# A change to a kernel

A Trainium2 kernel in raw Bass. Each change is traced through the code before it is run; then its result is given, and at the end why.

## The kernel

This version passes the check below. Parts that the changes do not touch are left out, as marked.

~~~python
from contextlib import ExitStack
import concourse.bass as bass
from concourse import mybir
F32 = mybir.dt.float32
BF16 = mybir.dt.bfloat16
ALU = mybir.AluOpType
ACT = mybir.ActivationFunctionType
AX = mybir.AxisListType
P = 128
LEVELS = 3
MAX_LEVELS = 2
BANK = 512
EPS = 1e-5
NEG = 1000000.0
PAIRS = [(0, 0), (1, 0), (2, 0), (0, 1), (1, 1), (0, 2)]
Q_RUNS = [(0, 0, 3), (3, 0, 2), (5, 0, 1)]
K_RUNS = [(0, 0, 3), (3, 1, 2), (5, 2, 1)]
MAX_ROW = 96
ROWS = MAX_ROW + MAX_LEVELS
HALF = 64
RING = 4
LAG = 11
V_RING = 6
DMA = 16
class Batch:
    def __init__(self, c):
        self.c = c
    def __add__(self, n):
        return Batch(self.c + n)
    def times(self, f, extra=0):
        return f * self.c + extra
    def uses(self, f, extra=0, ring=2):
        return f * (self.c // ring) + extra
    @property
    def index(self):
        return self.c
    def slot(self, ring=2):
        return self.c % ring
def reached(eng, semaphore, b, per_batch, extra=0):
    if b.times(per_batch, extra) > 0:
        eng.wait_ge(semaphore, b.times(per_batch, extra))
class Chain:
    def __init__(self, eng, sem):
        self.eng, self.sem, self.n = eng, sem, 0
    def mark(self, instruction):
        instruction.then_inc(self.sem, 1)
        self.n += 1
        return self.n
    def passed(self, mark):
        self.eng.wait_ge(self.sem, mark)
    def __call__(self, instruction):
        self.passed(self.mark(instruction))
def flamingo_kernel(nc, x, ctx_in, mask, g_xattn, g_ffn, Wq, bq, Wk, bk, Wv, bv, W_gate, W_qkv, out):
    B, T, C = x.shape
    H = W_gate.shape[0]
    DX = T // H
    DF = C // H
    PT = C // P
    GROUPS = 4
    HP = H // 2
    NP = len(PAIRS)
    MAX_X = NP * (DX + 1)
    ROWS_X = MAX_X + MAX_LEVELS
    assert T == P and C == PT * P and ROWS_X <= HALF and NP * DF == MAX_ROW
    assert P // GROUPS >= 2 * DX + 2 and H == GROUPS * GROUPS
    XATTN_SCALE = float(DX) ** -0.5
    FFN_SCALE = float(DF) ** -0.5
    pairs = nc.dram_tensor("pairs", (B, 2, NP, DX, 2, HP, C), BF16).ap()
    aug_pairs = nc.dram_tensor("aug_pairs", (B, 2, NP, C), BF16).ap()
    qf_levels = nc.dram_tensor("qf_levels", (B, LEVELS, DF, H, T), BF16).ap()
    with ExitStack() as stack:
        def sb(name, shape, dt=F32):
            return stack.enter_context(nc.sbuf_tensor(name, shape, dt))
        def sem(name):
            return stack.enter_context(nc.semaphore(name))
        psum = stack.enter_context(nc.psum_tensor("psum", [P, 8, BANK], F32))
        BANK_PV, BANK_A, BANK_B, BANK_C = 4, 5, 6, 7
        bank_max = [0, BANK_A, BANK_B]
        BANK_D = 1
        def bank_max_f(b, n):
            return BANK_D if b.c >= 1 and n % 2 else 0
        def bank_outputs(b):
            return BANK_PV if b.c == B - 1 else BANK_D
        def bank_back(b):
            return BANK_B if b.c == B - 1 else BANK_D
# ... lines 86 to 110 left out
        xs = sb("xs", [P, B, C])
# ... lines 112 to 145 left out
        gate_sum = sb("gate_sum", [P, 2])
# ... lines 147 to 151 left out
        kf_rows = sb("kf_rows", [P, ROWS], BF16)
        vf_cols = sb("vf_cols", [P, RING, P // GROUPS])
        kf_stack = sb("kf_stack", [ROWS, RING, T], BF16)
        neg_max_f = sb("neg_max_f", [P, H])
        maxf_levels = sb("maxf_levels", [P, MAX_LEVELS * H], BF16)
        maxf_rows = sb("maxf_rows", [MAX_LEVELS * H, P], BF16)
        probs_f = sb("probs_f", [P, 2, H * T])
        pvf_out = sb("pvf_out", [P, BANK])
        recip_f = sb("recip_f", [P, H])
        y_f = sb("y_f", [P, C])
        S = {}
        for name in (
            "weights_in bias_in gates_in bv_in maskrow_in mask_in qkv_in "
            "const_ready pool_chain dve_chain fill_ready ones_in causal_ready w_transposed w_copied "
            "wf_transposed wf_copied "
            "bias_ordered bias_mm bias_copied tanh_done aug_ready maskT_mm maskcol_ready aug_written vcols_zero vcols_ready "
            "norm_stats rstd_ready xn_ready qk_mm v_mm qk_copied v_added qk_masked qk_high qk_resid qk_mid qk_low v_ready "
            "scores_max max_taken max_split maxT_mm maxT_copied scores_exp exp_done pv_done pv_copied "
            "outT_mm attn_normed attnT_mm x_updated "
            "f_stats f_rstd f_xn f_xnT_mm f_xnT f_kg_mm f_v_mm f_q_mm f_logit_in f_logit f_gate_e f_k_selected f_v_selected f_q_copied f_q_high f_q_resid f_q_mid "
            "f_q_low f_kT_in f_kT_mm f_kT f_scores_max f_max_taken f_max_split f_maxT_mm f_maxT_copied f_scores_exp "
            "f_exp_done f_masked f_pv_done f_pv_copied f_outT_mm f_y_ready f_out_ready"
        ).split():
            S[name] = sem(name)
        in_loaded = [sem(f"in_loaded{i}") for i in range(RING)]
        x_loaded = [sem(f"x_loaded{i}") for i in range(2 * RING)]
        levels_out = [sem(f"levels_out{i}") for i in range(2)]
        stack_in = [sem(f"stack_in{i}") for i in range(RING)]
        max_in = [sem(f"max_in{i}") for i in range(2)]
        f_levels_out = [sem(f"f_levels_out{i}") for i in range(2)]
        f_stack_in = [sem(f"f_stack_in{i}") for i in range(2)]
        f_max_in = [sem(f"f_max_in{i}") for i in range(2)]
        out_written = sem("out_written")
        MAX_COLS = MAX_LEVELS * HP * PT
        LEVEL_DMAS = len(Q_RUNS) + len(K_RUNS)
        STACK_DMAS = 2 + 4
        def schedule(cross_step, causal_step):
            for s in range(-4, B + 2):
                cross_step(Batch(s))
            for s in range(1, B + 1):
                causal_step(Batch(s))
        def entering(s):
            return [s + 4] if live(s + 4) else []
        JOIN = B + 1
        def place(s, h):
            return s.c - JOIN, h
        def moments_due(s):
            if s.c == -4:
                return [Batch(1), Batch(2)]
            return [s + 6] if live(s + 6) else []
        K_AHEAD = 6
        K_COL, G_COL, V_COL = C, 2 * C, 2 * C + H
        FFN_WEIGHTS = 4
        def ffn_weights_due(s):
            return s.c - FFN_WEIGHTS if 0 <= s.c - FFN_WEIGHTS < 4 else None
        def live(b):
            return 0 <= b.c < B
        def lagged(s, n, lag, per_batch):
            return (s + -1, n - lag + per_batch) if n < lag else (s, n - lag)
        def write_k_levels(eng, b):
            for pair, level, n in K_RUNS:
                eng.dma_start(pairs[b.index][1, pair:pair + n].rearrange("n d r h c -> (d r h) n c"),
                              qk_levels[:, b.slot(), 1, level:level + 1, :].to_broadcast([P, n, C]))\
                    .then_inc(levels_out[b.slot()], DMA)
        block = stack.enter_context(nc.Block())
        @block.sync
        def _(sp):
            def load_x(b):
                sp.dma_start(xs[:, b, :], x[b]).then_inc(x_loaded[b % (2 * RING)], DMA)
            load_x(0)
            sp.dma_start(ctx[:, 0, :], ctx_in[0]).then_inc(in_loaded[0], DMA)
# ... lines 223 to 250 left out
            def write_levels(b):
                if not live(b):
                    return
                sp.wait_ge(S["qk_low"], b.times(1, 1))
                for pair, level, n in Q_RUNS:
                    sp.dma_start(pairs[b.index][0, pair:pair + n].rearrange("n d r h c -> (d r h) n c"),
                                 qk_levels[:, b.slot(), 0, level:level + n, :]).then_inc(levels_out[b.slot()], DMA)
                if b.c > 0:
                    write_k_levels(sp, b)
# ... lines 260 to 308 left out
            def write_f_levels(b):
                if not live(b):
                    return
                sp.wait_ge(S["f_q_low"], b.times(1, 1))
                for t in range(PT):
                    n = DF // PT
                    sp.dma_start(qf_levels[b.index][:, t * n:(t + 1) * n].rearrange("l d h c -> (d h) l c"),
                                 qf_lev[:, :, t * T:(t + 1) * T]).then_inc(f_levels_out[b.slot()], DMA)
            def load_f_stack(b):
                if not live(b):
                    return
                sp.wait_ge(f_levels_out[b.slot()], b.uses(PT * DMA, PT * DMA))
                for pair, level, n in Q_RUNS:
                    sp.dma_start(qf_stack[pair * DF:(pair + n) * DF, b.slot(RING), :, :],
                                 qf_levels[b.index][level:level + n].rearrange("l d h c -> (l d) h c"))\
                        .then_inc(f_stack_in[b.slot()], DMA)
            def load_f_max(b):
                if not live(b):
                    return
                sp.wait_ge(S["f_maxT_copied"], b.times(1, 1))
                sp.dma_start(qf_stack[MAX_ROW:ROWS, b.slot(RING), :, :], maxf_rows[:, :])\
                    .then_inc(f_max_in[b.slot()], DMA)
            def store(b):
                if not live(b):
                    return
                sp.wait_ge(S["f_out_ready"], b.times(1, 1))
                sp.dma_start(out[b.index], xs[:, b.index, :]).then_inc(out_written, DMA)
            def causal_step(s):
                load_f_stack(s + 2)
                load_f_max(s + 1)
                write_f_levels(s + 3)
                store(s + -1)
# ... lines 341 to 347 left out
        def _(pool):
# ... lines 349 to 355 left out
            def inverse_std(r, mv, ready, signal, b):
                pool.wait_ge(ready, b.times(1, 1))
                chain(nc.gpsimd.tensor_scalar(r, mv[:, 1:2], EPS, None, ALU.add))
                nc.gpsimd.tensor_tensor(r, r, half_power[:, :], ALU.pow).then_inc(signal, 1)
# ... lines 360 to 420 left out
            def causal_step(s):
                before, new, new2 = s + -1, s + 3, s + 4
                def mask_probs(b, n):
                    pool.wait_ge(S["f_exp_done"], b.times(4, n + 1))
                    part = probs_f[:, b.slot(), n * BANK:(n + 1) * BANK]
                    nc.gpsimd.affine_select(out=part, in_=part, compare_op=ALU.is_ge, fill=0.0, base=0,
                                            pattern=[[0, GROUPS], [1, T]], channel_multiplier=-1)\
                        .then_inc(S["f_masked"], 1)
                if live(s):
                    for n in range(4):
                        mask_probs(s, n)
                if live(new):
                    pool.wait_ge(S["f_q_high"], new.times(1, 1))
                    nc.gpsimd.tensor_tensor(qf_rest[:, :], qf_f[:, :], qf_lev[:, 0, :], ALU.subtract)\
                        .then_inc(S["f_q_resid"], 1)
                if live(new2):
                    inverse_std(rstd_f[:, :], meanvar_f, S["f_stats"], S["f_rstd"], new2)
                if live(new):
                    pool.wait_ge(S["f_q_mid"], new.times(1, 1))
                    nc.gpsimd.tensor_tensor(qf_lev[:, 2, :], qf_rest[:, :], qf_lev[:, 1, :], ALU.subtract)\
                        .then_inc(S["f_q_low"], 1)
                if live(before):
                    pool.wait_ge(S["f_y_ready"], before.times(1, 1))
                    nc.gpsimd.tensor_tensor(xs[:, before.index, :], y_f[:, :], xs[:, before.index, :], ALU.add)\
                        .then_inc(S["f_out_ready"], 1)
            schedule(cross_step, causal_step)
        @block.tensor
        def _(pe):
            mm = nc.tensor.matmul
            pe.wait_ge(S["weights_in"], 3 * DMA)
            pe.wait_ge(S["const_ready"], 2)
            for n in range(3):
                last = nc.tensor.transpose(psum[:, BANK_A, n * P:(n + 1) * P], w_rows[:, n, :], ident[:, :])
            last.then_inc(S["w_transposed"], 1)
            pe.wait_ge(S["bias_ordered"], 2)
            for n in range(2):
                last = mm(psum[:, BANK_B, n:n + 1], bias_perm[0:1, n, :], ones_row[0:1, 0:1], start=True, stop=True)
            last.then_inc(S["bias_mm"], 1)
            pe.wait_ge(S["w_copied"], 3)
            def turn_mask():
                pe.wait_ge(S["maskrow_in"], DMA)
                nc.tensor.transpose(psum[:, bank_max[0], 0:B * PT], mask_rows[:, :], ident[0:B * PT, 0:B * PT])\
                    .then_inc(S["maskT_mm"], 1)
            def project_k(b, turned):
                if live(turned):
                    pe.wait_ge(S["maxT_copied"], turned.times(1, 1))
                pe.wait_ge(in_loaded[b.slot(RING)], b.uses(2 * DMA, 2 * DMA, RING))
                reached(pe, S["v_added"], b, 1)
                mm(psum[:, BANK_C, C:2 * C], wT[:, 1, :], ctx[:, b.slot(RING), :], start=True, stop=True)\
                    .then_inc(S["qk_mm"], 1)
            def project_q(b, turned):
                pe.wait_ge(S["xn_ready"], b.times(1, 1))
                if turned:
                    pe.wait_ge(S["maxT_copied"], turned.times(1, 1))
                if b.c >= K_AHEAD:
                    pe.wait_ge(S["qk_copied"], b.times(2, 1))
                mm(psum[:, BANK_C, 0:C], wT[:, 0, :], xn[:, :], start=True, stop=True).then_inc(S["qk_mm"], 1)
            def project_v(b):
                pe.wait_ge(S["qk_copied"], b.times(2, 2))
                for t in range(PT):
                    last = mm(psum[:, BANK_C, t * P:(t + 1) * P], ctx[:, b.slot(RING), t * P:(t + 1) * P], wT[:, 2, :],
                              start=True, stop=True)
                last.then_inc(S["v_mm"], 1)
            def max_free(b, h):
                if h == 0:
                    pe.wait_ge(stack_in[b.slot(RING)], b.uses(STACK_DMAS * DMA, STACK_DMAS * DMA, RING))
                reached(pe, S["max_taken"], b, H, h + 1 - len(bank_max))
            def max_scores(b, h, t):
                first = h % 2 * HALF
                last = mm(psum[:, bank_max[b.times(H, h) % len(bank_max)], t * C:(t + 1) * C],
                          stacks[first:first + MAX_X, b.slot(RING), 0, h // 2, t * P:(t + 1) * P],
                          stacks[first:first + MAX_X, b.slot(RING), 1, h // 2, :], start=True, stop=True)
                if t == PT - 1:
                    last.then_inc(S["scores_max"], 1)
# ... lines 495 to 504 left out
            def exp_free(b, h):
                if h == 0:
                    if b.c == 0:
                        pe.wait_ge(S["ones_in"], 2 * DMA)
                    pe.wait_ge(max_in[b.slot()], b.uses(2 * DMA, 2 * DMA))
                reached(pe, S["exp_done"], b, H, h - 1)
            def exp_scores(b, h, t):
                first = h % 2 * HALF
                last = mm(psum[:, bank_exp[h % 2], t * C:(t + 1) * C],
                          stacks[first:first + ROWS_X, b.slot(RING), 1, h // 2, t * P:(t + 1) * P],
                          stacks[first:first + ROWS_X, b.slot(RING), 0, h // 2, :], start=True, stop=True)
                if t == PT - 1:
                    last.then_inc(S["scores_exp"], 1)
# ... lines 518 to 532 left out
            def turn_outputs(b):
                reached(pe, S["x_updated"], b, 1)
                pe.wait_ge(S["pv_copied"], b.times(1, 1))
                for t in range(PT):
                    for r in range(2):
                        n = t * 2 + r
                        last = nc.tensor.transpose(psum[:, bank_outputs(b), n * P:(n + 1) * P],
                                                   pv_out[:, r * C + t * P:r * C + (t + 1) * P], ident[:, :])
                last.then_inc(S["outT_mm"], 1)
            def turn_back(b):
                pe.wait_ge(S["attn_normed"], b.times(1, 1))
                if b.c == B - 1:
                    pe.wait_ge(S["f_xnT"], 4)
                for t in range(PT):
                    last = nc.tensor.transpose(psum[:, bank_back(b), t * P:(t + 1) * P], attn_t[:, t, :], ident[:, :])
                last.then_inc(S["attnT_mm"], 1)
# ... lines 549 to 641 left out
            def bank_turn_x(b):
                return BANK_C if b.c == 0 else BANK_B
            def f_turn_x(b):
                pe.wait_ge(S["f_xn"], b.times(1, 1))
                if b.c == 0:
                    pe.wait_ge(S["maxT_copied"], B - 1)
                for c in range(PT):
                    last = nc.tensor.transpose(psum[:, bank_turn_x(b), c * T:(c + 1) * T], xn_f[:, c * P:(c + 1) * P], ident[:, :])
                last.then_inc(S["f_xnT_mm"], 1)
            def f_project_kg(b):
                reached(pe, S["f_k_selected"], b, 1)
                pe.wait_ge(S["f_xnT"], b.times(1, 1))
                for c in range(PT):
                    last = mm(psum[:, BANK_A, 0:C + H], xnT[:, c, :], wfT[:, c, K_COL:K_COL + C + H],
                              start=(c == 0), stop=(c == PT - 1))
                last.then_inc(S["f_kg_mm"], 1)
            def f_project_v(b):
                pe.wait_ge(S["f_q_copied"], b.times(1, 1))
                for c in range(PT):
                    last = mm(psum[:, BANK_C, C:2 * C], xnT[:, c, :], wfT[:, c, V_COL:V_COL + C],
                              start=(c == 0), stop=(c == PT - 1))
                last.then_inc(S["f_v_mm"], 1)
            def f_project_q(b):
                pe.wait_ge(S["f_xnT"], b.times(1, 1))
                reached(pe, S["f_v_selected"], b, 1)
                if b.c < 2:
                    pe.wait_ge(S["maxT_copied"], B - 1 + b.c)
                for t in range(PT):
                    for c in range(PT):
                        last = mm(psum[:, BANK_C, t * T:(t + 1) * T], wfT[:, c, t * P:(t + 1) * P], xnT[:, c, :],
                                  start=(c == 0), stop=(c == PT - 1))
                last.then_inc(S["f_q_mm"], 1)
            def f_turn_k(b):
                pe.wait_ge(S["f_kT_in"], b.times(1, 1))
                if b.c == 1:
                    pe.wait_ge(S["f_maxT_copied"], 1)
                nc.tensor.transpose(psum[0:ROWS, bank_max_f(b, 0), 0:T // 2].bitcast(BF16), kf_rows[:, :],
                                    ident_bf[:, :]).then_inc(S["f_kT_mm"], 1)
            def f_max_scores(b, n):
                if n == 0:
                    pe.wait_ge(S["f_kT"], b.times(1, 1))
                    pe.wait_ge(f_stack_in[b.slot()], b.uses(len(Q_RUNS) * DMA, len(Q_RUNS) * DMA))
                if n == (0 if b.c < 1 else 1):
                    reached(pe, S["f_maxT_copied"], b, 1)
                    if b.c == 1:
                        pe.wait_ge(S["x_updated"], B - 1)
                reached(pe, S["f_max_taken"], b, 4, n if b.c < 1 else n - 1)
                bank = bank_max_f(b, n)
                mm(psum[:, bank, :].rearrange("p (h t) -> p h t", h=GROUPS), ident_bf[:, :],
                   causal_bf[:, :].unsqueeze(1).to_broadcast([P, GROUPS, T]), start=True, stop=False,
                   skip_group_check=True)
                for j in range(GROUPS):
                    last = mm(psum[:, bank, j * T:(j + 1) * T],
                              qf_stack[0:MAX_ROW, b.slot(RING), GROUPS * n + j, :],
                              kf_stack[0:MAX_ROW, b.slot(RING), :], start=False, stop=(j == GROUPS - 1),
                              skip_group_check=True)
                last.then_inc(S["f_scores_max"], 1)
            def f_turn_max(b):
                pe.wait_ge(S["f_max_split"], b.times(1, 1))
                nc.tensor.transpose(psum[0:MAX_LEVELS * H, bank_max_f(b, 1), 0:P // 2].bitcast(BF16), maxf_levels[:, :],
                                    ident_bf[:, :]).then_inc(S["f_maxT_mm"], 1)
            def f_exp_scores(b, n):
                if n == 0:
                    pe.wait_ge(f_max_in[b.slot()], b.uses(DMA, DMA))
                reached(pe, S["f_exp_done"], b, 4, n - 1)
                mm(psum[:, bank_exp[n % 2], :], kf_stack[:, b.slot(RING), :],
                   qf_stack[:, b.slot(RING), GROUPS * n:GROUPS * (n + 1), :], start=True, stop=True)\
                    .then_inc(S["f_scores_exp"], 1)
            def f_value_product(b):
                pe.wait_ge(S["f_masked"], b.times(4, 4))
                if b.c == 0:
                    pe.wait_ge(S["attn_normed"], B)
                for n in range(GROUPS):
                    last = mm(psum[32 * n:32 * (n + 1), BANK_PV, :], vf_cols[:, b.slot(RING), :],
                              probs_f[:, b.slot(), n * BANK:(n + 1) * BANK], start=True, stop=True)
                last.then_inc(S["f_pv_done"], 1)
            def f_turn_outputs(b):
                pe.wait_ge(S["f_pv_copied"], b.times(1, 1))
                for j in range(GROUPS):
                    last = nc.tensor.transpose(psum[:, BANK_B, j * P:(j + 1) * P], pvf_out[:, j * T:(j + 1) * T],
                                               ident[:, :])
                last.then_inc(S["f_outT_mm"], 1)
            def f_units(s):
                before, nxt, new = s + -1, s + 1, s + 3
                for n in range(4):
                    if live(s):
                        f_exp_scores(s, n)
                    if live(nxt):
                        f_max_scores(nxt, n)
                    if n == 0 and s.c == 0:
                        turn_outputs(Batch(B - 1))
                    if n == 2 and live(new):
                        f_turn_x(new)
            def f_after_units(s):
                before, nxt, nxt2, new = s + -1, s + 1, s + 2, s + 3
                if live(new):
                    f_project_q(new)
                if live(before):
                    if not live(new):
                        reached(pe, S["f_y_ready"], before, 1)
                    f_turn_outputs(before)
                if live(nxt):
                    f_turn_max(nxt)
                if live(s):
                    f_value_product(s)
                if live(new):
                    f_project_kg(new)
                if live(nxt2):
                    f_turn_k(nxt2)
                if live(new):
                    f_project_v(new)
            def causal_step(s):
                f_units(s)
                f_after_units(s)
            schedule(cross_step, causal_step)
        @block.scalar
        def _(act):
            def copy(dst, src, bias=0.0, scale=1.0, function=ACT.Copy):
                return nc.scalar.activation(dst, src, function, bias=bias, scale=scale)
            for n, w in enumerate((Wq, Wk, Wv)):
                act.dma_start(w_rows[:, n, :], w).then_inc(S["weights_in"], DMA)
            for n, v in enumerate((bq, bk)):
                act.dma_start(bias_rows[:, n, :], v.rearrange("(a n) -> a n", a=1)).then_inc(S["bias_in"], DMA)
            act.wait_ge(S["bias_in"], 2 * DMA)
            for n, scale in enumerate((XATTN_SCALE, 1.0)):
                copy(bias_perm[:, n, :].rearrange("a (d r h) -> a d r h", r=2, h=HP),
                     bias_rows[:, n, :].rearrange("a (h r d) -> a d r h", r=2, d=DX), scale=scale).then_inc(S["bias_ordered"], 1)
            act.wait_ge(S["bias_mm"], 1)
            for n in range(2):
                copy(bias_col[:, n:n + 1], psum[:, BANK_B, n:n + 1]).then_inc(S["bias_copied"], 1)
            def cross_step(s):
                before = s + -1
                def copy_max(b):
                    act.wait_ge(S["maxT_mm"], b.times(1, 1))
                    if b.c >= 1:
                        last = b + -1
                        act.wait_ge(max_in[last.slot()], last.uses(2 * DMA, 2 * DMA))
                    copy(max_rows[:, :], psum[0:MAX_LEVELS * H * PT, BANK_C, 0:P // 2].bitcast(BF16))\
                        .then_inc(S["maxT_copied"], 1)
# ... lines 781 to 796 left out
                def copy_projection(b, n):
                    if b.c == 0 and n == 1:
                        act.wait_ge(S["bias_copied"], 2)
                    act.wait_ge(S["qk_mm"], b.times(2, 2 if b.c < K_AHEAD else 2 - n))
                    if n == 1:
                        reached(act, S["qk_masked"], b, 1)
                    copy(qk_raw[:, n, :], psum[:, BANK_C, n * C:(n + 1) * C], bias=bias_col[:, n:n + 1],
                         function=ACT.Identity).then_inc(S["qk_copied"], 1)
                for h in range(H):
                    b, e = lagged(s, h, LAG, H)
                    quad, j = divmod(e, GROUPS)
                    if h == 15 and live(before):
                        act.wait_ge(S["pv_done"], before.times(4, 4))
                        copy(pv_out[:, :], psum[:, BANK_PV, :]).then_inc(S["pv_copied"], 1)
                    if live(b):
                        act.wait_ge(S["scores_exp"], b.times(H, e + 1))
# ... lines 813 to 820 left out
                    for new in entering(s):
# ... lines 822 to 826 left out
                        if n in (0, 1):
                            if n == 0:
# ... lines 829 to 831 left out
                                act.wait_ge(S["qk_masked"], new.times(1, 1))
                            copy(qk_levels[:, new.slot(), n, 0, :], qk_f[:, n, :]).then_inc(S["qk_high"], 1)
                        n = h - 12
                        if n in (0, 1):
                            if n == 0:
                                act.wait_ge(S["qk_resid"], new.times(1, 1))
                            copy(qk_levels[:, new.slot(), n, 1, :], qk_rest[:, n, :]).then_inc(S["qk_mid"], 1)
                    if h == 0 and K_AHEAD <= s.c + 4 < B:
                        copy_projection(s + 4, 1)
# ... lines 841 to 843 left out
                    if h == 7 and s.c == -4:
                        act.wait_ge(S["maskT_mm"], 1)
                        copy(mask_col[:, :], psum[:, bank_max[0], 0:B * PT]).then_inc(S["maskcol_ready"], 1)
                    if h == 15 and s.c == -3:
                        act.wait_ge(S["gates_in"], 2 * DMA)
# ... lines 849 to 886 left out
            def f_weigh_heads(b):
                act.wait_ge(S["f_logit"], b.times(1, 1))
                nc.scalar.activation(gate_e[:, :], neg_logit[:, :], ACT.Exp, bias=top_neg[:, 0:1], scale=-1.0,
                                     accum_out=gate_sum[:, 0:1]).then_inc(S["f_gate_e"], 1)
            def f_copy_x(b):
                act.wait_ge(S["f_xnT_mm"], b.times(1, 1))
                copy(xnT[:, :, :], psum[:, BANK_C if b.c == 0 else BANK_B, 0:PT * T].rearrange("p (c t) -> p c t", c=PT))\
                    .then_inc(S["f_xnT"], 1)
            def f_copy_q(b):
                act.wait_ge(S["f_q_mm"], b.times(1, 1))
                reached(act, S["f_q_low"], b, 1)
                copy(qf_f[:, :], psum[:, BANK_C, 0:PT * T]).then_inc(S["f_q_copied"], 1)
            def f_copy_logit(b):
                act.wait_ge(S["f_kg_mm"], b.times(1, 1))
                copy(neg_logit[:, :], psum[:, BANK_A, C:C + H], scale=-1.0).then_inc(S["f_logit_in"], 1)
            def f_high_q(b):
                act.wait_ge(S["f_q_copied"], b.times(1, 1))
                if b.c >= 1:
                    last = b + -1
                    act.wait_ge(f_levels_out[last.slot()], last.uses(PT * DMA, PT * DMA))
                copy(qf_lev[:, 0, :], qf_f[:, :]).then_inc(S["f_q_high"], 1)
            def f_mid_q(b):
                act.wait_ge(S["f_q_resid"], b.times(1, 1))
                copy(qf_lev[:, 1, :], qf_rest[:, :]).then_inc(S["f_q_mid"], 1)
            def f_copy_max(b):
                act.wait_ge(S["f_maxT_mm"], b.times(1, 1))
                if b.c >= 1:
                    last = b + -1
                    act.wait_ge(f_max_in[last.slot()], last.uses(DMA, DMA))
                copy(maxf_rows[:, :], psum[0:MAX_LEVELS * H, bank_max_f(b, 1), 0:P // 2].bitcast(BF16))\
                    .then_inc(S["f_maxT_copied"], 1)
            def f_copy_values(b):
                act.wait_ge(S["f_pv_done"], b.times(1, 1))
                copy(pvf_out[:, :], psum[:, BANK_PV, :]).then_inc(S["f_pv_copied"], 1)
            def f_copy_k(b):
                act.wait_ge(S["f_kT_mm"], b.times(1, 1))
                copy(kf_stack[:, b.slot(RING), :], psum[0:ROWS, bank_max_f(b, 0), 0:T // 2].bitcast(BF16))\
                    .then_inc(S["f_kT"], 1)
            def causal_step(s):
                before, nxt, nxt2, new = s + -1, s + 1, s + 2, s + 3
                if live(nxt2):
                    f_weigh_heads(nxt2)
                for n in range(4):
                    if n == 3 and live(new):
                        f_copy_x(new)
                    if live(s):
                        act.wait_ge(S["f_scores_exp"], s.times(4, n + 1))
                        nc.scalar.activation(probs_f[:, s.slot(), n * BANK:(n + 1) * BANK], psum[:, bank_exp[n % 2], :],
                                             ACT.Exp).then_inc(S["f_exp_done"], 1)
                if live(new):
                    f_copy_q(new)
                if live(nxt):
                    f_copy_max(nxt)
                if live(new):
                    f_high_q(new)
                if live(s):
                    f_copy_values(s)
                if live(new):
                    f_mid_q(new)
                    f_copy_logit(new)
                if live(nxt2):
                    f_copy_k(nxt2)
            schedule(cross_step, causal_step)
        @block.vector
        def _(dve):
            chain = Chain(dve, S["dve_chain"])
            v = nc.vector
            v.memset(v_cols[:, 0], 0.0).then_inc(S["vcols_zero"], 1)
            def copy_weights():
                dve.wait_ge(S["w_transposed"], 1)
                v.tensor_scalar(wT[:, 0, :].rearrange("p (d r h) -> p h r d", r=2, h=HP),
                                psum[:, BANK_A, 0:P].rearrange("p (h r d) -> p h r d", r=2, h=HP),
                                XATTN_SCALE, None, ALU.mult).then_inc(S["w_copied"], 1)
                v.tensor_copy(wT[:, 1, :].rearrange("p (d r h) -> p h r d", r=2, h=HP),
                              psum[:, BANK_A, P:2 * P].rearrange("p (h r d) -> p h r d", r=2, h=HP)).then_inc(S["w_copied"], 1)
                v.tensor_copy(wT[:, 2, :], psum[:, BANK_A, 2 * P:3 * P]).then_inc(S["w_copied"], 1)
            def split_mask():
                dve.wait_ge(S["mask_in"], DMA)
# ... lines 965 to 971 left out
            def split_max(part, neg, levels, signal, mark):
                if part == 0:
                    return chain.mark(v.tensor_copy(levels[0], neg))
                chain.passed(mark)
                v.tensor_tensor(levels[1], neg, levels[0], ALU.subtract).then_inc(signal, 1)
            def moments(part, b, st, mv, signal, mark=None):
                if part == 0:
                    return chain.mark(v.bn_stats(st, xs[:, b.index, :]))
                chain.passed(mark)
                v.bn_aggr(mv, st).then_inc(signal, 1)
            def normalise(b, dst, mv, r, signal):
                v.tensor_scalar(dst[:, :], xs[:, b.index, :], mv[:, 0:1], r, ALU.subtract, ALU.mult)\
                    .then_inc(signal, 1)
            def normalise_outputs(part, b, mark=None):
                rows = psum[:, bank_outputs(b), :].rearrange("p (g j x) -> p g j x", g=2 * PT, j=GROUPS)
                if part == 0:
# ... lines 988 to 1002 left out
            def cross_step(s):
                out_b, nxt = s + -2, s + 1
                split = stat = norm = None
                def split_part(part, mark):
                    return split_max(part, neg_max[:, s.slot()], [max_levels[:, :, l, :] for l in range(MAX_LEVELS)],
                                     S["max_split"], mark)
                def moments_part(part, b, mark=None):
                    i = b.slot(RING)
                    if part == 0:
                        dve.wait_ge(x_loaded[b.slot(2 * RING)], b.uses(DMA, DMA, 2 * RING))
                    return moments(part, b, stats[:, i, :], meanvar[:, i, :], S["norm_stats"], mark)
# ... lines 1014 to 1021 left out
                for h in range(H):
                    if live(nxt):
                        dve.wait_ge(S["scores_max"], nxt.times(H, h + 1))
                        v.tensor_reduce(out=neg_max[:, nxt.slot(), h % 2, h // 2 * PT:(h // 2 + 1) * PT],
                                        in_=psum[:, bank_max[nxt.times(H, h) % len(bank_max)], :]
# ... lines 1027 to 1097 left out
                    if h == 9 and live(out_b):
                        dve.wait_ge(S["attnT_mm"], out_b.times(1, 1))
                        v.tensor_tensor(xs[:, out_b.index, :], psum[:, bank_back(out_b), 0:C], xs[:, out_b.index, :], ALU.add)\
                            .then_inc(S["x_updated"], 1)
            def lay_out_k(part, mark):
# ... lines 1103 to 1112 left out
                v.tensor_tensor(k_rows[:, 5, :], kf_rest[:, 0, :], k_rows[:, 3, :], ALU.subtract).then_inc(S["f_kT_in"], 1)
            def finish(part, b, mark=None):
                rows = psum[:, BANK_B, :].rearrange("p (j g x) -> p j g x", j=GROUPS, g=GROUPS)
                if part == 0:
                    dve.wait_ge(S["f_outT_mm"], b.times(1, 1))
                    return chain.mark(v.reciprocal(recip_f[:, :].rearrange("p (j g) -> p j g", j=GROUPS), rows[:, :, :, DF]))
                reached(dve, S["f_out_ready"], b, 1)
                chain.passed(mark)
                v.tensor_tensor(y_f[:, :].rearrange("p (g j d) -> p j g d", g=GROUPS, j=GROUPS), rows[:, :, :, 0:DF],
                                recip_f[:, :].rearrange("p (j g) -> p j g", j=GROUPS).unsqueeze(3)
                                .to_broadcast([P, GROUPS, GROUPS, DF]), ALU.mult).then_inc(S["f_y_ready"], 1)
            class Causal:
                def __init__(self, s):
                    self.before, self.nxt, self.nxt2, self.new, self.new2 = s + -1, s + 1, s + 2, s + 3, s + 4
                    self.head = self.recip = self.gate = self.value = None
                def reduce_max(self, n):
                    nxt = self.nxt
                    if live(nxt):
                        dve.wait_ge(S["f_scores_max"], nxt.times(4, n + 1))
                        v.tensor_reduce(out=neg_max_f[:, n * GROUPS:(n + 1) * GROUPS],
                                        in_=psum[:, bank_max_f(nxt, n), :]
                                        .rearrange("p (h t) -> p h t", h=GROUPS), op=ALU.max, axis=AX.X, negate=True)\
                            .then_inc(S["f_max_taken"], 1)
                def split_part(self, part, mark=None):
                    if live(self.nxt):
                        return split_max(part, neg_max_f[:, :],
                                         [maxf_levels[:, l * H:(l + 1) * H] for l in range(MAX_LEVELS)],
                                         S["f_max_split"], mark)
                def moments_next(self):
                    new2 = self.new2
                    if live(new2):
                        if new2.c == 0:
                            dve.wait_ge(S["causal_ready"], 1)
                        stat = moments(0, new2, stats_f[:, :], meanvar_f[:, :], S["f_stats"])
                        moments(1, new2, stats_f[:, :], meanvar_f[:, :], S["f_stats"], stat)
                def normalise_new(self):
                    new = self.new
                    if live(new):
                        reached(dve, S["f_xnT_mm"], new, 1)
                        dve.wait_ge(S["f_rstd"], new.times(1, 1))
                        normalise(new, xn_f, meanvar_f, rstd_f[:, :], S["f_xn"])
                def top_logit(self):
                    nxt2 = self.nxt2
                    if live(nxt2):
                        dve.wait_ge(S["f_logit_in"], nxt2.times(1, 1))
                        v.tensor_reduce(out=top_neg[:, 0:1], in_=neg_logit[:, :], op=ALU.min, axis=AX.X)\
                            .then_inc(S["f_logit"], 1)
                def rank_top(self):
                    nxt2 = self.nxt2
                    if live(nxt2):
                        dve.wait_ge(S["f_logit"], nxt2.times(1, 1))
                        head = chain.mark(v.scalar_tensor_tensor(rank[:, :], neg_logit[:, :], top_neg[:, 0:1],
                                                                 first_head[:, :], ALU.is_le, ALU.mult))
                        chain.passed(head)
                        self.head = chain.mark(v.tensor_reduce(out=rank_top[:, :], in_=rank[:, :], op=ALU.max, axis=AX.X))
                def rank_heads(self):
                    self.top_logit()
                    self.rank_top()
                def choose(self, n, columns, signal):
                    chain.passed(self.head)
                    v.scalar_tensor_tensor(kv_sel[:, n], rank[:, :].unsqueeze(1).to_broadcast([P, DF, H]),
                                           rank_top[:, 0:1], columns.rearrange("p (d h) -> p d h", h=H),
                                           ALU.is_ge, ALU.mult).then_inc(signal, 1)
                def choose_value(self):
                    nxt2 = self.nxt2
                    if live(nxt2):
                        dve.wait_ge(S["f_v_mm"], nxt2.times(1, 1))
                        if nxt2.c == 0:
                            dve.wait_ge(S["maxT_copied"], B)
                        self.choose(1, psum[:, BANK_C, C:2 * C], S["f_v_selected"])
                def choose_key(self):
                    nxt2 = self.nxt2
                    if live(nxt2):
                        dve.wait_ge(S["f_kg_mm"], nxt2.times(1, 1))
                        self.choose(0, psum[:, BANK_A, 0:C], S["f_k_selected"])
                    if live(self.before):
                        self.recip = finish(0, self.before)
                    if live(nxt2):
                        dve.wait_ge(S["f_k_selected"], nxt2.times(1, 1))
                        kv = chain.mark(v.tensor_reduce(out=kv_one[:, 0, :], in_=kv_sel[:, 0], op=ALU.add, axis=AX.X))
                        for part in range(3):
                            kv = lay_out_k(part, kv)
                        lay_out_k(3, kv)
                def sum_values(self):
                    nxt2 = self.nxt2
                    if live(nxt2):
                        dve.wait_ge(S["f_v_selected"], nxt2.times(1, 1))
                        self.value = chain.mark(v.tensor_reduce(out=kv_one[:, 1, :], in_=kv_sel[:, 1], op=ALU.add, axis=AX.X))
                def weigh_values(self):
                    nxt2 = self.nxt2
                    if live(nxt2):
                        chain.passed(self.gate)
                        chain.passed(self.value)
                        v.tensor_scalar(vf_cols[:, nxt2.slot(RING), 0:DF], kv_one[:, 1, :], gate_sum[:, 1:2], gates[:, 1:2],
                                        ALU.mult, ALU.mult)
                def enter(self):
                    self.rank_heads()
                    self.normalise_new()
                def first_maxima(self):
                    self.reduce_max(0)
                    self.choose_value()
                def maxima(self):
                    nxt, nxt2 = self.nxt, self.nxt2
                    self.reduce_max(1)
                    self.sum_values()
                    self.reduce_max(2)
                    self.reduce_max(3)
                    if live(nxt):
                        dve.wait_ge(S["f_max_taken"], nxt.times(4, 4))
                    split = self.split_part(0)
                    if live(nxt2):
                        dve.wait_ge(S["f_gate_e"], nxt2.times(1, 1))
                        self.gate = chain.mark(v.reciprocal(gate_sum[:, 1:2], gate_sum[:, 0:1]))
                    self.split_part(1, split)
                def values(self):
                    self.choose_key()
                    self.moments_next()
                    self.weigh_values()
                    if live(self.before):
                        finish(1, self.before, self.recip)
            def causal_step(s):
                step = Causal(s)
                step.enter()
                step.first_maxima()
                step.maxima()
                step.values()
            ramp = {c: Causal(Batch(c)) for c in (-4, -3, -2, -1, 0)}
            schedule(cross_step, causal_step)
_INS = ['x', 'ctx_2048', 'mask_Bx1x2048_fk1', 'g_xattn', 'g_ffn', 'L0_xattn_Wq', 'L0_xattn_bq', 'L0_xattn_Wk',
        'L0_xattn_bk', 'L0_xattn_Wv', 'L0_xattn_bv', 'L0_ffn_W_gate', 'L0_ffn_W_qkv']
def kernel(**inputs):
    import numpy as _np
    import concourse.bacc as _bacc
    from concourse import mybir as _mybir
    from concourse.bass_utils import run_bass_kernel_spmd as _run
    nc = _bacc.Bacc("TRN2", target_bir_lowering=False, num_devices=1)
    arrays, args = {}, []
    for name in _INS:
        a = _np.ascontiguousarray(inputs[name])
        arrays[f"in_{name}"] = a
        args.append(nc.dram_tensor(f"in_{name}", a.shape, _mybir.dt.from_np(a.dtype), kind="ExternalInput").ap())
    x = inputs["x"]
    out = nc.dram_tensor("out", x.shape, _mybir.dt.float32, kind="ExternalOutput").ap()
# ... lines 1256 to 1259 left out
~~~

## The check

Each version is built for the chip and then run in the instruction-level simulator with its race detector on. The run must end, and the outputs must be finite and agree with the reference within bounds. A version can fail by a data race, a semaphore race, a deadlock, NaN or inf, wrong values, a read of memory that it has not written, or a refusal by the build. The simulator fills memory that was never written with NaN and refuses most reads of bytes that still belong to an earlier tile.

## Change 1, to the kernel above

~~~diff
--- before.py
+++ after.py
@@ -170,7 +170,7 @@
             "outT_mm attn_normed attnT_mm x_updated "
             "f_stats f_rstd f_xn f_xnT_mm f_xnT f_kg_mm f_v_mm f_q_mm f_logit_in f_logit f_gate_e f_k_selected f_v_selected f_q_copied f_q_high f_q_resid f_q_mid "
             "f_q_low f_kT_in f_kT_mm f_kT f_scores_max f_max_taken f_max_split f_maxT_mm f_maxT_copied f_scores_exp "
-            "f_exp_done f_masked f_pv_done f_pv_copied f_outT_mm f_y_ready f_out_ready"
+            "f_exp_done f_masked f_pv_done f_pv_copied f_outT_mm f_y_ready f_out_ready f_pv_half"
         ).split():
             S[name] = sem(name)
         in_loaded = [sem(f"in_loaded{i}") for i in range(RING)]
@@ -202,8 +202,11 @@
         K_AHEAD = 6
         K_COL, G_COL, V_COL = C, 2 * C, 2 * C + H
         FFN_WEIGHTS = 4
+        LAST = B - 1
         def ffn_weights_due(s):
             return s.c - FFN_WEIGHTS if 0 <= s.c - FFN_WEIGHTS < 4 else None
+        def bank_values(b):
+            return BANK_A if b.c == LAST else BANK_PV
         def live(b):
             return 0 <= b.c < B
         def lagged(s, n, lag, per_batch):
@@ -439,7 +442,7 @@
                     pool.wait_ge(S["f_q_mid"], new.times(1, 1))
                     nc.gpsimd.tensor_tensor(qf_lev[:, 2, :], qf_rest[:, :], qf_lev[:, 1, :], ALU.subtract)\
                         .then_inc(S["f_q_low"], 1)
-                if live(before):
+                if live(before) and before.c < LAST:
                     pool.wait_ge(S["f_y_ready"], before.times(1, 1))
                     nc.gpsimd.tensor_tensor(xs[:, before.index, :], y_f[:, :], xs[:, before.index, :], ALU.add)\
                         .then_inc(S["f_out_ready"], 1)
@@ -675,6 +678,8 @@
                 pe.wait_ge(S["f_kT_in"], b.times(1, 1))
                 if b.c == 1:
                     pe.wait_ge(S["f_maxT_copied"], 1)
+                if b.c == LAST:
+                    pe.wait_ge(S["f_max_taken"], 4 * (LAST - 1) + 3)
                 nc.tensor.transpose(psum[0:ROWS, bank_max_f(b, 0), 0:T // 2].bitcast(BF16), kf_rows[:, :],
                                     ident_bf[:, :]).then_inc(S["f_kT_mm"], 1)
             def f_max_scores(b, n):
@@ -708,16 +713,25 @@
                    qf_stack[:, b.slot(RING), GROUPS * n:GROUPS * (n + 1), :], start=True, stop=True)\
                     .then_inc(S["f_scores_exp"], 1)
             def f_value_product(b):
-                pe.wait_ge(S["f_masked"], b.times(4, 4))
+                late = b.c >= LAST - 1
+                if not late:
+                    pe.wait_ge(S["f_masked"], b.times(4, 4))
                 if b.c == 0:
                     pe.wait_ge(S["attn_normed"], B)
+                if b.c == LAST:
+                    pe.wait_ge(S["f_k_selected"], B)
+                    pe.wait_ge(S["f_logit_in"], B)
                 for n in range(GROUPS):
-                    last = mm(psum[32 * n:32 * (n + 1), BANK_PV, :], vf_cols[:, b.slot(RING), :],
+                    if late:
+                        pe.wait_ge(S["f_masked"], b.times(4, n + 1))
+                    last = mm(psum[32 * n:32 * (n + 1), bank_values(b), :], vf_cols[:, b.slot(RING), :],
                               probs_f[:, b.slot(), n * BANK:(n + 1) * BANK], start=True, stop=True)
                 last.then_inc(S["f_pv_done"], 1)
             def f_turn_outputs(b):
                 pe.wait_ge(S["f_pv_copied"], b.times(1, 1))
                 for j in range(GROUPS):
+                    if b.c == LAST and j == GROUPS // 2:
+                        pe.wait_ge(S["f_pv_half"], 1)
                     last = nc.tensor.transpose(psum[:, BANK_B, j * P:(j + 1) * P], pvf_out[:, j * T:(j + 1) * T],
                                                ident[:, :])
                 last.then_inc(S["f_outT_mm"], 1)
@@ -726,8 +740,10 @@
                 for n in range(4):
                     if live(s):
                         f_exp_scores(s, n)
-                    if live(nxt):
+                    if live(nxt) and nxt.c < LAST:
                         f_max_scores(nxt, n)
+                    if n == 1 and nxt.c == LAST:
+                        f_turn_max(nxt)
                     if n == 0 and s.c == 0:
                         turn_outputs(Batch(B - 1))
                     if n == 2 and live(new):
@@ -740,14 +756,19 @@
                     if not live(new):
                         reached(pe, S["f_y_ready"], before, 1)
                     f_turn_outputs(before)
-                if live(nxt):
+                if nxt2.c == LAST:
+                    f_turn_k(nxt2)
+                if live(nxt) and nxt.c < LAST:
                     f_turn_max(nxt)
                 if live(s):
                     f_value_product(s)
                 if live(new):
                     f_project_kg(new)
-                if live(nxt2):
+                if live(nxt2) and nxt2.c < LAST:
                     f_turn_k(nxt2)
+                if nxt2.c == LAST:
+                    for n in range(4):
+                        f_max_scores(nxt2, n)
                 if live(new):
                     f_project_v(new)
             def causal_step(s):
@@ -917,7 +938,11 @@
                     .then_inc(S["f_maxT_copied"], 1)
             def f_copy_values(b):
                 act.wait_ge(S["f_pv_done"], b.times(1, 1))
-                copy(pvf_out[:, :], psum[:, BANK_PV, :]).then_inc(S["f_pv_copied"], 1)
+                if b.c == LAST:
+                    act.wait_ge(S["f_outT_mm"], LAST)
+                    copy(pvf_out[:, 0:C], psum[:, bank_values(b), 0:C]).then_inc(S["f_pv_copied"], 1)
+                else:
+                    copy(pvf_out[:, :], psum[:, bank_values(b), :]).then_inc(S["f_pv_copied"], 1)
             def f_copy_k(b):
                 act.wait_ge(S["f_kT_mm"], b.times(1, 1))
                 copy(kf_stack[:, b.slot(RING), :], psum[0:ROWS, bank_max_f(b, 0), 0:T // 2].bitcast(BF16))\
@@ -933,18 +958,22 @@
                         act.wait_ge(S["f_scores_exp"], s.times(4, n + 1))
                         nc.scalar.activation(probs_f[:, s.slot(), n * BANK:(n + 1) * BANK], psum[:, bank_exp[n % 2], :],
                                              ACT.Exp).then_inc(S["f_exp_done"], 1)
+                    if n == 1 and nxt.c == LAST:
+                        f_copy_max(nxt)
                 if live(new):
                     f_copy_q(new)
-                if live(nxt):
+                if nxt2.c == LAST:
+                    f_copy_k(nxt2)
+                if live(nxt) and nxt.c < LAST:
                     f_copy_max(nxt)
                 if live(new):
                     f_high_q(new)
-                if live(s):
+                if live(s) and s.c != LAST - 1:
                     f_copy_values(s)
                 if live(new):
                     f_mid_q(new)
                     f_copy_logit(new)
-                if live(nxt2):
+                if live(nxt2) and nxt2.c < LAST:
                     f_copy_k(nxt2)
             schedule(cross_step, causal_step)
         @block.vector
@@ -1123,10 +1152,11 @@
                                 .to_broadcast([P, GROUPS, GROUPS, DF]), ALU.mult).then_inc(S["f_y_ready"], 1)
             class Causal:
                 def __init__(self, s):
+                    self.s = s
                     self.before, self.nxt, self.nxt2, self.new, self.new2 = s + -1, s + 1, s + 2, s + 3, s + 4
                     self.head = self.recip = self.gate = self.value = None
-                def reduce_max(self, n):
-                    nxt = self.nxt
+                def reduce_max(self, n, nxt=None):
+                    nxt = nxt or self.nxt
                     if live(nxt):
                         dve.wait_ge(S["f_scores_max"], nxt.times(4, n + 1))
                         v.tensor_reduce(out=neg_max_f[:, n * GROUPS:(n + 1) * GROUPS],
@@ -1134,7 +1164,10 @@
                                         .rearrange("p (h t) -> p h t", h=GROUPS), op=ALU.max, axis=AX.X, negate=True)\
                             .then_inc(S["f_max_taken"], 1)
                 def split_part(self, part, mark=None):
-                    if live(self.nxt):
+                    if live(self.nxt) and self.nxt.c < LAST:
+                        return self.split_levels(part, mark)
+                def split_levels(self, part, mark=None):
+                    if True:
                         return split_max(part, neg_max_f[:, :],
                                          [maxf_levels[:, l * H:(l + 1) * H] for l in range(MAX_LEVELS)],
                                          S["f_max_split"], mark)
@@ -1185,7 +1218,7 @@
                     if live(nxt2):
                         dve.wait_ge(S["f_kg_mm"], nxt2.times(1, 1))
                         self.choose(0, psum[:, BANK_A, 0:C], S["f_k_selected"])
-                    if live(self.before):
+                    if live(self.before) and nxt2.c != LAST:
                         self.recip = finish(0, self.before)
                     if live(nxt2):
                         dve.wait_ge(S["f_k_selected"], nxt2.times(1, 1))
@@ -1230,8 +1263,51 @@
                     self.weigh_values()
                     if live(self.before):
                         finish(1, self.before, self.recip)
+            def key_of_last(step):
+                nxt, nxt2 = step.nxt, step.nxt2
+                step.rank_heads()
+                step.reduce_max(0)
+                step.choose_key()
+                for n in range(1, 4):
+                    step.reduce_max(n)
+                dve.wait_ge(S["f_max_taken"], nxt.times(4, 4))
+                split = step.split_part(0)
+                dve.wait_ge(S["f_gate_e"], nxt2.times(1, 1))
+                step.gate = chain.mark(v.reciprocal(gate_sum[:, 1:2], gate_sum[:, 0:1]))
+                step.split_part(1, split)
+                finish(1, step.before, finish(0, step.before))
+                for n in range(4):
+                    step.reduce_max(n, nxt2)
+                dve.wait_ge(S["f_max_taken"], nxt2.times(4, 4))
+                dve.wait_ge(S["f_maxT_mm"], LAST)
+                split = step.split_levels(0)
+                step.split_levels(1, split)
+                step.choose_value()
+                step.sum_values()
+                step.weigh_values()
+            def after_last_key(step):
+                s, before = step.s, step.before
+                if live(before):
+                    finish(1, before, finish(0, before))
+                if s.c == LAST - 1:
+                    dve.wait_ge(S["f_pv_done"], s.times(1, 1))
+                    dve.wait_ge(S["f_outT_mm"], s.times(1))
+                    v.tensor_copy(pvf_out[:, :], psum[:, bank_values(s), :]).then_inc(S["f_pv_copied"], 1)
+                if s.c == LAST:
+                    dve.wait_ge(S["f_pv_done"], s.times(1, 1))
+                    dve.wait_ge(S["f_outT_mm"], s.times(1))
+                    v.tensor_copy(pvf_out[:, C:2 * C], psum[:, bank_values(s), C:2 * C]).then_inc(S["f_pv_half"], 1)
+                if before.c == LAST:
+                    dve.wait_ge(S["f_y_ready"], B)
+                    v.tensor_tensor(xs[:, LAST, :], y_f[:, :], xs[:, LAST, :], ALU.add).then_inc(S["f_out_ready"], 1)
             def causal_step(s):
                 step = Causal(s)
+                if s.c == LAST - 2:
+                    key_of_last(step)
+                    return
+                if s.c > LAST - 2:
+                    after_last_key(step)
+                    return
                 step.enter()
                 step.first_maxima()
                 step.maxima()
~~~

### Trace

1. The hunks in order.
   - Semaphore `f_pv_half` is added.
   - `LAST = B - 1` and `bank_values` are added: BANK_A for the last batch, BANK_PV otherwise.
   - Pool skips the final add for LAST.
   - `f_turn_k` gains a `f_max_taken` wait for LAST.
   - `f_value_product` waits on masks one at a time for the last two batches, and for LAST also on `f_k_selected` and `f_logit_in`.
   - `f_turn_outputs` waits on `f_pv_half` at j = 2 for LAST.
   - PE moves `f_turn_k(LAST)`, `f_max_scores(LAST)` and `f_turn_max(LAST)` earlier.
   - ACT splits `f_copy_values`, skips it for LAST-1, and moves `f_copy_k` and `f_copy_max`.
   - DVE gains `key_of_last`, `after_last_key` and a parameter on `reduce_max`; `choose_key` skips `finish(0)` when nxt2 is LAST.

2. Sizes: MAX_ROW is 96 = 6·DF, so DF = 16. H = GROUPS² = 16, so C = 256, PT = 2 and 2C = 512 = BANK. B is not printed; B = 8 is used for counts, so LAST = 7, and the special steps are s = 5, 6, 7, 8. A middle trip, s = 3 (nxt 4, nxt2 5), takes none of the LAST arms; each `< LAST` test holds and the old order stays.

3. PE at s = 5. `f_units` runs exp(5,n) and max(6,n). After that come `f_turn_outputs(4)`, `f_turn_k(7)`, `f_turn_max(6)`, `f_value_product(5)` and `f_max_scores(7,0..3)`. Is bank 0 free for `f_turn_k(7)`? It waits `f_max_taken >= 4*6+3 = 27`, so n = 0 to 2 of batch 6 are reduced, and bank 0 was last used by n = 2. n = 3 uses bank 1. Closed.

4. Max scores of 7. n = 0 waits `f_kT >= 8` (the ACT copy out of bank 0) and `f_max_taken >= 27`. n = 1 waits `f_maxT_copied >= 7` (ACT's copy of batch 6 out of bank 1) and 28. n = 2 waits 29 and n = 3 waits 30. The `f_stack_in[1]` wait is 3·48+48 = 192, fed by `load_f_stack(s + 2)` in SP step 5. That load needs `write_f_levels(7)` from SP step 4, and SP step 5 issues it before `load_f_max(6)`. No early fill is possible, as no ninth batch exists.

5. Does s = 5 deadlock? DVE `key_of_last(5)` runs rank_heads (logit 8 was produced in ACT step 4), reduce(6,0), choose_key giving `f_kT_in` 8, reduce(6,1..3), split of 6, finish(4), reduce(7,0..3), split of 7. PE needs `f_kT_in` 8 and taken 27 for `f_turn_k`; both precede any DVE wait on that transpose. `f_turn_max(6)` needs split 7, which comes before finish(4). finish(0,4) waits `f_outT_mm >= 5`, from a transpose ahead of `f_turn_k` on PE. `f_gate_e >= 8` comes at the start of ACT step 5. ACT then does exp(5), `f_copy_k(7)`, `f_copy_max(6)`, the same order as PE's transposes. No cycle.

6. kf_rows reuse: `lay_out_k` is partly left out. It now follows only reduce(6,0), but that waits `f_scores_max >= 25`, and max(6,0) follows `f_turn_k(6)` on PE. The Trainium skill's TensorE page has matmuls completing in program order, so the old transpose has read kf_rows.

7. maxf_levels: split of 7 overwrites what `f_turn_max(6)` reads. `dve.wait_ge(S["f_maxT_mm"], LAST)` asks for 7, which is batch 6's transpose. neg_max_f is rewritten only after DVE has waited for the chained reciprocal of finish(0,4), which follows the subtraction. `f_max_taken >= 32` precedes the copy. Closed.

8. `f_turn_max(7)` sits in PE step 6 after exp(6,1). It waits `f_max_split >= 8`, which follows reduce(7,3) of bank 1. ACT's `f_copy_max(7)` comes after exp(6,1), waiting `f_maxT_mm >= 8` and `f_max_in[0] >= 64`, batch 6's load. exp(6,2) on PE then waits `f_exp_done >= 25`, already issued on ACT. Closed without a cycle.

9. Does the value column of batch 7 reach PE in time? `weigh_values` has no semaphore and now runs after the split of 7, so the chain through that split no longer covers it. PE step 7 first waits `f_y_ready >= 6` from finish(1,5), which DVE issues in step 6 after `weigh_values`. It also waits `f_pv_copied >= 7`, another later DVE instruction. VectorE is strict FIFO and both events follow the write, so `f_value_product(7)` is ordered. Slot 3's earlier reader was batch 3, long finished.

10. pvf_out and f_pv_copied. ACT copies batches 0 to 5, DVE copies 6, ACT copies half of 7. The DVE copy waits `f_pv_done >= 7` and `f_outT_mm >= 6`; PE issued value(6) after `f_turn_outputs(5)`, which waited `f_pv_copied >= 6`. So increments 6, 7 and 8 are ordered. For batch 7 both engines wait `f_pv_done >= 8` and `f_outT_mm >= 7`, so the transposes of 6 are finished. The halves 0:256 and 256:512 are disjoint, and PE takes them at j = 0,1 and j = 2,3 behind `f_pv_copied >= 8` and `f_pv_half >= 1`.

11. probs_f: exp(7) rewrites slot 1, which value(5) read. ACT's `f_copy_values(5)` waits `f_pv_done >= 6` before it. Batch 6's skipped ACT copy would have protected slot 0 for a batch 8 that does not exist.

12. Banks for the values. value(6) into bank 4 follows `f_pv_copied >= 6`. value(7) into BANK_A follows `f_k_selected >= 8` and `f_logit_in >= 8`, the two last readers. `f_turn_outputs(5)`, (6) and (7) into BANK_B wait `f_y_ready` 5, 6 and 7, so finish of 4, 5 and 6 has read it.

13. One bank is read by two engines: ACT `psum[:, bank_values(b), 0:C]` and DVE `psum[:, bank_values(s), C:2 * C]`, both BANK_A, all quadrants, released by the same waits. Nothing separates them. The Trainium skill's PSUM page lists ScalarE-read with VectorE-read on one bank and quadrant as PSUM_COLLISION, disjoint columns included, so on silicon this is a real hazard. Both are reads, so no value conflicts in a model that compares reads with writes. The printed code guards disjoint-column pairs with a PE write (`project_k` waits `v_added`), which does not show whether read-read pairs are reported. This stays open as the main risk.

14. The final add. DVE finish(1,7) waits `f_out_ready >= 7`, Pool's add of batch 6, so the DVE increment is the eighth and y_f is free. `dve.wait_ge(S["f_y_ready"], B)` orders y_f before the fp32 SBUF add. `store(7)` waits 8. Pool does not touch xs of batch 7. Closed.

15. Legality: DVE and ACT read fp32 PSUM and write fp32 SBUF; `tensor_copy` has one PSUM input. The matmul outputs start at partitions 0, 32, 64 and 96 as before. `f_pv_half` is one more semaphore; the listed ones come to 115 with it, of the 256 on the core, of which some are reserved.

16. Forecast: dependencies, counts and queue orders all close. The riskiest new ordering is the unsignalled `vf_cols` write, closed by `reached(pe, S["f_y_ready"], before, 1)` in PE step 7. What remains is the simultaneous ACT and DVE read of BANK_A. If the detector counts read against read, the version fails with B; a detector that needs a write lets it through. A pass is more likely.

Verdict before the run: it passes the check (chance of passing: 66 in 100).

### Result

The version failed with a data race.

~~~text
PsumBankConflict: PSUM bank conflict (core 0): DVE READ(psum) and the earlier Activation READ(psum) both use PSUM bank 5, partitions 0-31, and nothing orders them: the earlier instruction is Activation instruction #612 and engine DVE is only synchronized with Activation instructions through #611.
Prior Instruction I-6189 : ACT Activation wait:S[f_outT_mm]>=15 out=[dt.float32@pvf_out_set:[[512, 128], [1, 256]]] in=[dt.float32@psum_set+2560:[[4096, 128], [1, 256]], 0, 1, 0] func=ActivationFunctionType.Copy  update:S[f_pv_copied]++1
Current Instruction I-7929 : DVE TensorCopy wait:S[f_outT_mm]>=15 out=[dt.float32@pvf_out_set+256:[[512, 128], [1, 256]]] in=[dt.float32@psum_set+2816:[[4096, 128], [1, 256]]]  update:S[f_pv_half]++1
~~~

## Why change 1 failed

Another version passed the same check. Against the failing version:

~~~diff
--- before.py
+++ after.py
@@ -170,7 +170,7 @@
             "outT_mm attn_normed attnT_mm x_updated "
             "f_stats f_rstd f_xn f_xnT_mm f_xnT f_kg_mm f_v_mm f_q_mm f_logit_in f_logit f_gate_e f_k_selected f_v_selected f_q_copied f_q_high f_q_resid f_q_mid "
             "f_q_low f_kT_in f_kT_mm f_kT f_scores_max f_max_taken f_max_split f_maxT_mm f_maxT_copied f_scores_exp "
-            "f_exp_done f_masked f_pv_done f_pv_copied f_outT_mm f_y_ready f_out_ready f_pv_half"
+            "f_exp_done f_masked f_pv_done f_pv_copied f_outT_mm f_y_ready f_out_ready"
         ).split():
             S[name] = sem(name)
         in_loaded = [sem(f"in_loaded{i}") for i in range(RING)]
@@ -730,8 +730,6 @@
             def f_turn_outputs(b):
                 pe.wait_ge(S["f_pv_copied"], b.times(1, 1))
                 for j in range(GROUPS):
-                    if b.c == LAST and j == GROUPS // 2:
-                        pe.wait_ge(S["f_pv_half"], 1)
                     last = nc.tensor.transpose(psum[:, BANK_B, j * P:(j + 1) * P], pvf_out[:, j * T:(j + 1) * T],
                                                ident[:, :])
                 last.then_inc(S["f_outT_mm"], 1)
@@ -940,9 +938,7 @@
                 act.wait_ge(S["f_pv_done"], b.times(1, 1))
                 if b.c == LAST:
                     act.wait_ge(S["f_outT_mm"], LAST)
-                    copy(pvf_out[:, 0:C], psum[:, bank_values(b), 0:C]).then_inc(S["f_pv_copied"], 1)
-                else:
-                    copy(pvf_out[:, :], psum[:, bank_values(b), :]).then_inc(S["f_pv_copied"], 1)
+                copy(pvf_out[:, :], psum[:, bank_values(b), :]).then_inc(S["f_pv_copied"], 1)
             def f_copy_k(b):
                 act.wait_ge(S["f_kT_mm"], b.times(1, 1))
                 copy(kf_stack[:, b.slot(RING), :], psum[0:ROWS, bank_max_f(b, 0), 0:T // 2].bitcast(BF16))\
@@ -1293,10 +1289,6 @@
                     dve.wait_ge(S["f_pv_done"], s.times(1, 1))
                     dve.wait_ge(S["f_outT_mm"], s.times(1))
                     v.tensor_copy(pvf_out[:, :], psum[:, bank_values(s), :]).then_inc(S["f_pv_copied"], 1)
-                if s.c == LAST:
-                    dve.wait_ge(S["f_pv_done"], s.times(1, 1))
-                    dve.wait_ge(S["f_outT_mm"], s.times(1))
-                    v.tensor_copy(pvf_out[:, C:2 * C], psum[:, bank_values(s), C:2 * C]).then_inc(S["f_pv_half"], 1)
                 if before.c == LAST:
                     dve.wait_ge(S["f_y_ready"], B)
                     v.tensor_tensor(xs[:, LAST, :], y_f[:, :], xs[:, LAST, :], ALU.add).then_inc(S["f_out_ready"], 1)
~~~

For the last batch, the copy out of PSUM is split between two engines. ACT runs `copy(pvf_out[:, 0:C], psum[:, bank_values(b), 0:C])`, and DVE runs `v.tensor_copy(pvf_out[:, C:2 * C], psum[:, bank_values(s), C:2 * C])`. `bank_values` gives BANK_A for both. The message's offsets confirm it: 2560 = 5·512 and 2816 = 5·512 + 256, both bank 5.

Both copies wait for the same `f_pv_done` count and for `f_outT_mm` >= 15, which are PE increments. Those waits order each copy after PE, not one copy after the other. `f_pv_copied` and `f_pv_half` are awaited only by PE. DVE is therefore synchronized with Activation through #611, and the read is #612. The columns are disjoint, but the conflict is counted per bank and quadrant, and the message names partitions 0-31.

The deciding rule is on the Trainium skill's PSUM page, and the message applies it: two engines in one bank × quadrant collide, reads against reads included. That page measured ScalarE-read with VectorE-read raising `PSUM_COLLISION`, mostly with wrong data. If the copies overlap on a chip it is harmed too; this kernel was not run there.

The repair deletes the DVE half, `f_pv_half` and its wait, and gives ACT the whole copy. That cures the fault, since one engine reads the bank.

The trace in hindsight. Step 13 found the pair, the bank and the skill rule, then discounted them: "Both are reads, so no value conflicts in a model that compares reads with writes." That checker model was assumed. The check lists a race detector, and the skill rule includes reads against reads.

The printed code also showed such pairs kept apart. In BANK_A, ACT's `f_copy_logit` reads C:C+H and DVE's `choose_key` reads 0:C. DVE first waits `f_logit_in` in `top_logit`, so the two reads are ordered. In BANK_C, ACT's `f_copy_q` precedes DVE's `choose_value` through PE's wait on `f_q_copied` and then `f_v_mm`. Step 13 looked only at a pair with a PE write. Step 16 therefore forecast a pass over an access that nothing ordered.

Step 2 used B = 8 as an assumption. The message's `f_outT_mm` >= 15 makes LAST 15 and B 16, so the special steps are s = 13 to 16 and the wait in step 3 is 4·14 + 3 = 59. The ordering arguments do not change.

To carry over. When a PSUM evacuation is split between ScalarE and VectorE, check that a semaphore orders the two reads whenever they share a bank and quadrant; disjoint columns and read-only access do not help.
